# A change to a kernel

A Trainium2 kernel in raw Bass. Each change is traced through the code before it is run; then its result is given, and at the end why.

## The inputs

The reference program's inputs, by name, type and shape:

~~~text
x: float32 [6250, 512]
src: int32 [106250]
dst: int32 [106250]
edge_type_4: int32 [106250]
L0_gnn_self_W: float32 [512, 512]
L0_gnn_self_b: float32 [512]
L0_gnn_rel_W: float32 [4, 512, 512]
L0_gnn_rel_b: float32 [4, 512]
L0_gnn_ln1_w: float32 [512]
L0_gnn_ln1_b: float32 [512]
L0_gnn_W1: float32 [512, 1024]
L0_gnn_b1: float32 [1024]
L0_gnn_W2: float32 [1024, 512]
L0_gnn_b2: float32 [512]
L0_gnn_ln2_w: float32 [512]
L0_gnn_ln2_b: float32 [512]
L1_gnn_W_f: float32 [512, 4, 64]
L1_gnn_att_src_f: float32 [4, 64]
L1_gnn_att_dst_f: float32 [4, 64]
L1_gnn_bias_f: float32 [256]
L1_gnn_W_b: float32 [512, 4, 64]
L1_gnn_att_src_b: float32 [4, 64]
L1_gnn_att_dst_b: float32 [4, 64]
L1_gnn_bias_b: float32 [256]
L1_gnn_W_fuse: float32 [512, 512]
L1_gnn_b_fuse: float32 [512]
L1_gnn_bn_gamma: float32 [512]
L1_gnn_bn_beta: float32 [512]
~~~

## The kernel

This version passes the check below. Parts that the changes do not touch are left out, as marked.

~~~python
from contextlib import ExitStack
import concourse.bass as bass
from concourse import mybir
ALU = mybir.AluOpType
ACT = mybir.ActivationFunctionType
F32 = mybir.dt.float32
BF16 = mybir.dt.bfloat16
I32 = mybir.dt.int32
AX = mybir.AxisListType
P = 128
N = 6250
E = 106250
D = 512
R = 4
KD = D // P
# ... lines 16 to 19 left out
NB = (N + P - 1) // P
NPAD = NB * P
LAST = N - (NB - 1) * P
EC = 832
SG = 2
SE = SG * P
NG = (E + NB * (SE - 1)) // SE
NTILE = NG * SG
# ... lines 28 to 36 left out
TYPE_BITS = 2
LOCAL_BITS = 7
OTHER_BITS = 13
NODE_MASK = (1 << OTHER_BITS) - 1
KEY_AT = TYPE_BITS + OTHER_BITS
BASE = 3 << 28
LAST_KEY = 1.9999998807907104
PAD_NODE = NPAD - 1
COLS = 1024
TROWS = COLS // P
NTILE_UP = (NTILE + TROWS - 1) // TROWS * TROWS
NG_UP = NTILE_UP // SG
BT = 4
# ... lines 50 to 57 stand in the diff
    with eng.Fori(0, rounds) as j:
# ... lines 59 to 67 stand in the diff
def reused(k, ring):
    return not isinstance(k, int) or k >= ring
def program(nc, a):
    x, out = a["x"], a["out"]
    with ExitStack() as whole:
# ... lines 73 to 78 left out
        place_rows = [dram(f"place_rows{d}", (P * COLS + P, 1)) for d in range(2)]
        local_rows = [dram(f"local_rows{d}", (P * COLS, 1), BF16) for d in range(2)]
        fresh_rows = [dram(f"fresh_rows{d}", (P * COLS, 1)) for d in range(2)]
        names = set()
        def sems(ctx, text):
            got = []
            for n in text.split():
                assert n not in names, n
                names.add(n)
                got.append(ctx.enter_context(nc.semaphore(n)))
            return got
        def sb(ctx, name, shape, dt=F32):
            return ctx.enter_context(nc.sbuf_tensor(name, shape, dt))
# ... lines 92 to 99 stand in the diff
        group_block = sb(whole, "group_block", [P, 2, NG_UP], I32)
        recs = sb(whole, "recs", [P, 2, NTILE_UP])
# ... lines 102 to 113 stand in the diff
                    sort_and_project(nc, a, dict(locals()))
# ... lines 115 to 121 stand in the diff
                gat_edges(nc, a, dict(locals()))
            fuse(nc, a, dict(locals()))
def sort_units():
    first, second = [], []
    for d, to in ((0, first), (1, second)):
# ... lines 127 to 141 left out
def sort_plan(first_step, slot_us):
    cost = {0: 1.5, 1: 1.9, 2: 1.5}
    slots, ends, left, at = {}, [], slot_us[1], (first_step, 1)
    for n, (d, kind, q) in enumerate(sort_units()):
        for m, (stride, how) in enumerate(unit_stages(kind, q)):
            while left < cost[how] / 2:
                at = (at[0], at[1] + 1) if at[1] < R else (at[0] + 1, 0)
                left += slot_us[at[1]]
            slots.setdefault(at, []).append((n, m))
            left -= cost[how]
        ends.append(at)
# ... lines 153 to 159 stand in the diff
    with ExitStack() as ctx:
        w = room[:, 0:KD * W5].rearrange("p (k f) -> p k f", k=KD)
        bias = room[:, KD * W5:(KD + 1) * W5]
# ... lines 163 to 169 stand in the diff
        key_block = room[:, at:at + 2 * EC].rearrange("p (d c) -> p d c", d=2)
        signs = room[:, at + 2 * EC:at + 3 * EC]
        half_past = sb(ctx, "half_past", [P, NB])
# ... lines 173 to 175 left out
        missing_int = sb(ctx, "missing_int", [P, NB], I32)
# ... lines 177 to 181 left out
        xin = sb(ctx, "xinA", [P, 2, D])
        stats = sb(ctx, "statsA", [P, 2, 6])
        mv = sb(ctx, "mvA", [P, 2, 2])
        sd = sb(ctx, "sdA", [P, 2])
        rstd = sb(ctx, "rstdA", [P, 2])
        shift = sb(ctx, "shiftA", [P, 2])
# ... lines 188 to 192 left out
        (s_const, s_edge, s_bias, s_chain, s_key, s_half, s_above, s_counts, s_totals, s_padded,
         s_sort0, s_sort1, s_turned, s_back) = sems(
            ctx, "a_const a_edge a_bias a_chain a_key a_half a_above a_counts a_totals a_padded "
                 "a_sort0 a_sort1 a_turned a_back")
        (s_x0, s_x1, s_stats, s_mv, s_sd, s_rstd, s_shift, s_h, s_t, s_hT, s_o, s_copied, s_self,
         s_rel0, s_rel1, s_out0, s_out1) = sems(
            ctx, "a_x0 a_x1 a_stats a_mv a_sd a_rstd a_shift a_h a_t a_hT a_o a_copied a_self "
                 "a_rel0 a_rel1 a_out0 a_out1")
        s_w = sems(ctx, " ".join(f"a_w{i}" for i in range(R + 1)))
# ... lines 202 to 209 stand in the diff
        ops = {0: 2, 1: 4, 2: 2}
        done, held = {}, {}
        total, buf, latest = [0, 0], [1, 1], [None, None]
        before = {}
        for n, (d, kind, q) in enumerate(units):
            before[n], latest[d] = latest[d], n
            for m, (stride, how) in enumerate(unit_stages(kind, q)):
# ... lines 217 to 228 left out
        def _(pool):
            G = nc.gpsimd
            G.memset(ident[:], 0.0).then_inc(s_const, 1)
            G.memset(ones[:], 1.0).then_inc(s_const, 1)
            G.iota(row_int[:], [[P, 2]], base=0, channel_multiplier=1).then_inc(s_const, 1)
            pool.wait_ge(s_const, 3)
            G.affine_select(out=ident[:], in_=ident[:], compare_op=ALU.not_equal, fill=1.0, base=0,
                            pattern=[[-1, P]], channel_multiplier=1).then_inc(s_const, 1)
            G.iota(iota_row[:], [[1, P]], base=0, channel_multiplier=0,
                   allow_small_or_imprecise_dtypes=True).then_inc(s_const, 1)
# ... lines 239 to 255 stand in the diff
                             a["L0_gnn_rel_W"][r].rearrange("(k p) f -> p k f", p=P)).then_inc(s_w[r], 16)
            sp.dma_start(w[:, :, R * D:], a["L0_gnn_self_W"].rearrange("(k p) f -> p k f", p=P)).then_inc(s_w[R], 16)
            sp.dma_start(bias[:, 0:R * D], a["L0_gnn_rel_b"].rearrange("r f -> (r f)").partition_broadcast(P)).then_inc(s_bias, 16)
            sp.dma_start(bias[:, R * D:], a["L0_gnn_self_b"].partition_broadcast(P)).then_inc(s_bias, 16)
# ... lines 260 to 265 left out
        def _(dve):
            V = nc.vector
            chain = [0]
            def link(ins):
                chain[0] += 1
                ins.then_inc(s_chain, 1)
                dve.wait_ge(s_chain, chain[0])
            V.memset(eps_col[:], LN_EPS)
            for d in range(2):
# ... lines 275 to 280 stand in the diff
                V.tensor_copy(key_block[:, d, :], key_int).then_inc(s_key, 1)
                dve.wait_ge(s_key, d + 1)
            for d in range(2):
                link(V.tensor_scalar(key_int, edge[:, 1 - d], KEY_AT, BASE, ALU.logical_shift_left, ALU.bitwise_or))
                link(V.scalar_tensor_tensor(low, edge[:, d], float(R), edge[:, 2], ALU.mult, ALU.add))
                link(V.tensor_tensor(runs[:, d, 0, 0:EC].bitcast(I32), key_int, low, ALU.bitwise_or))
            link(V.tensor_scalar(pad_key[:], pad_key[:], KEY_AT + LOCAL_BITS, BASE, ALU.logical_shift_left, ALU.bitwise_or))
# ... lines 288 to 294 left out
            def count(d):
                dve.wait_ge(s_above, (d + 1) * NB)
                link(V.tensor_tensor(counts[:, d], above[:, d, 0:NB], above[:, d, 1:NB + 1], ALU.subtract))
                V.tensor_scalar(counts[:, d], counts[:, d], 0.5, None, ALU.mult).then_inc(s_counts, 1)
# ... lines 299 to 311 left out
            def stage(n, m):
# ... lines 313 to 317 left out
                if m == 0 and before[n] is not None:
                    dve.wait_ge(s_back, 2 * (before[n] + 1))
                elif m > 0:
                    dve.wait_ge(s_sort[d], done[n, m])
                if how == 1:
                    x = come.rearrange("p (m par two s) -> p m par two s", par=2, two=2, s=stride)
                    y = go.rearrange("p (m par two s) -> p m par two s", par=2, two=2, s=stride)
                    for par in range(2):
                        turned, kept = x[:, :, par, 1 - par, :], x[:, :, par, par, :]
                        V.scalar_tensor_tensor(y[:, :, par, 0, :], turned, -1.0, kept, ALU.mult, ALU.min).then_inc(s_sort[d], 1)
                        V.scalar_tensor_tensor(y[:, :, par, 1, :], turned, -1.0, kept, ALU.mult, ALU.max).then_inc(s_sort[d], 1)
# ... lines 329 to 331 left out
                if how == 2:
                    V.scalar_tensor_tensor(y[:, :, 0, :], x[:, :, 1, :], -1.0, x[:, :, 0, :], ALU.mult, ALU.min).then_inc(s_sort[d], 1)
                    V.scalar_tensor_tensor(y[:, :, 1, :], x[:, :, 1, :], -1.0, x[:, :, 0, :], ALU.mult, ALU.max).then_inc(s_sort[d], 1)
# ... lines 335 to 337 left out
            def tables(d):
                dve.wait_ge(s_back, 2 * (latest[d] + 1))
                bits = recs[:, d].bitcast(I32)
                if d == 0:
                    unpack(V, link, bits[:, 0:NTILE], scratch[:, 0:NTILE], flag[:, 0:NTILE], rel_idx[:], True, 0, local[:])
# ... lines 343 to 354 stand in the diff
                if 2 <= q < NB:
                    dve.wait_ge(s_rel_out[u], 8 * (q - u))
                    dve.wait_ge(s_base_out[u], 8 * (q - u))
                for i in range(R + 1):
                    if 0 <= q < NB:
# ... lines 360 to 378 stand in the diff
                        if i == 0 and k == FIRST[d]:
                            pad(d)
                    for n, m in slots.get((k, i), []):
                        stage(n, m)
            for d in range(2):
                tables(d)
        @block.scalar
        def _(act):
# ... lines 387 to 389 left out
            def count(some):
                for n in range(counted[0], min(counted[0] + some, 2 * NB)):
                    d, b = n // NB, n % NB
                    act.wait_ge(s_key, d + 1)
                    if n:
                        act.wait_ge(s_above, n)
                    S.activation(signs, key_block[:, d], ACT.Sign, bias=half_past[:, b:b + 1],
                                 accum_out=above[:, d, b + 1:b + 2]).then_inc(s_above, 1)
                counted[0] = min(counted[0] + some, 2 * NB)
            def back(n):
                d = units[n][0]
                act.wait_ge(s_turned, n + 1)
                if n == latest[d]:
                    for i in range(2):
                        S.copy(recs[:, d].rearrange("c (p j) -> c j p", j=TROWS)[:, 4 * i:4 * i + 4],
                               p_turn[:, i * 512:(i + 1) * 512].rearrange("c (j p) -> c j p", p=P)[:, :, 0:NTILE_UP // TROWS]).then_inc(s_back, 1)
# ... lines 406 to 412 stand in the diff
                    act.wait_ge(s_mv, k + 1)
                    S.activation(sd[:, u:u + 1], mv[:, u, 1:2], ACT.Sqrt, bias=eps_col[:]).then_inc(s_sd, 1)
                    act.wait_ge(s_shift, k + 1)
                    if k >= 2:
# ... lines 417 to 423 stand in the diff
                    act.wait_ge(s_t, k + 1)
# ... lines 425 to 430 stand in the diff
                    act.dma_start(g["rel_rows"].rearrange("(n r) f -> n (r f)", r=R)[q * P:(q + 1) * P],
                                  o[:, u, 0:R * D]).then_inc(s_rel_out[u], 16)
                    act.wait_ge(s_copied, q * (R + 1) + (R + 1))
                    act.dma_start(g["base_rows"][q * P:(q + 1) * P], o[:, u, R * D:]).then_inc(s_base_out[u], 16)
        @block.tensor
        def _(pe):
            T = nc.tensor
            def totals(d):
                pe.wait_ge(s_counts, d + 1)
                T.matmul(p_turn[:, d * 64:d * 64 + NB], ones[:], counts[:, d], start=True, stop=True).then_inc(s_totals, 1)
# ... lines 441 to 451 left out
            pe.wait_ge(s_const, NCONST)
            for k in range(NB + 2):
                u = k % 2
                if k < NB:
                    pe.wait_ge(s_h, k + 1)
# ... lines 457 to 482 left out
def unpack(V, link, recs, scratch, flag, idx, by_type, first, local):
    link(V.tensor_scalar(scratch, recs, KEY_AT, P - 1, ALU.logical_shift_right, ALU.bitwise_and))
    link(V.tensor_copy(local, scratch))
    link(V.tensor_scalar(scratch, recs, TYPE_BITS, NODE_MASK, ALU.logical_shift_right, ALU.bitwise_and))
    link(V.tensor_scalar(flag, scratch, float(N) - 0.5, float(P), ALU.is_ge, ALU.mult))
    link(V.tensor_tensor(local, local, flag, ALU.add))
    if by_type:
        link(V.tensor_scalar(idx, recs, NODE_MASK * R + R - 1, None, ALU.bitwise_and))
        link(V.tensor_scalar(idx, idx, float(NPAD * R - 1), None, ALU.min))
    else:
        link(V.tensor_scalar(idx, scratch, float(NPAD - 1), float(first), ALU.min, ALU.add))
def relational_edges(nc, a, g):
    acc, group_block = g["acc"], g["group_block"]
    ones, iota_row = g["ones"], g["iota_row"]
    sb, ps, sems = g["sb"], g["ps"], g["sems"]
    RING, RP = 4, 2
    W1 = D + 1
    with ExitStack() as ctx:
        rel_idx, local = g["rel_idx"], g["local"]
        stage = sb(ctx, "stageB", [P, RING, SG], I32)
# ... lines 503 to 520 stand in the diff
            sp.dma_start(g["w2"][:], a["L0_gnn_W2"].rearrange("(k p) f -> p k f", p=P)).then_inc(g["s_node_w"], 16)
            for d, t in enumerate("fb"):
                sp.dma_start(g["wg"][:, :, d * H * C:(d + 1) * H * C],
                             a["L1_gnn_W_" + t].rearrange("(k p) h c -> p k (h c)", p=P)).then_inc(g["s_node_w"], 16)
            def flat(rows, first):
                return rows[first:first + P * COLS].rearrange("(p c) o -> p (c o)", p=P)
            sp.wait_ge(s_sentinel, 1)
# ... lines 528 to 541 stand in the diff
            def step(k, u, r):
# ... lines 543 to 548 stand in the diff
            def step(k, u, r):
                pool.wait_ge(s_stage, k + 1)
                pool.nop(nofuse=True)
                if reused(k, RING):
                    pool.wait_ge(s_sum, k - (RING - 1))
                    pool.nop(nofuse=True)
                for j in range(SG):
                    nc.gpsimd.indirect_dma_start(
                        out=rows[u][j][:], out_offset=None, in_=g["rel_rows"],
                        in_offset=bass.IndirectOffsetOnAxis(ap=stage[:, u, j:j + 1], axis=0)).then_inc(s_rows[u], 16)
            run_steps(pool, NG, RING, 0, step)
        @block.vector
# ... lines 561 to 597 stand in the diff
                if live(k, NG):
                    if reused(k, RP):
                        dve.wait_ge(s_sum, k - 1)
                    for j in range(SG):
                        V.tensor_scalar(hot[:, u % RP, j], iota_row[:], local[:, bass.ds(k * SG + j, 1)], None,
# ... lines 603 to 613 stand in the diff
            def step(k, u, r):
                v = u % RP
                pe.wait_ge(s_hot, k * SG + SG)
                if reused(k, RP):
                    pe.wait_ge(s_add, k)
                pe.wait_ge(s_rows[u], r * (16 * SG) + 16 * SG)
                for j in range(SG):
                    T.matmul(p_sum[:, v, 0:D], hot[:, v, j], rows[u][j][:], start=(j == 0), stop=(j == SG - 1))
                    m = T.matmul(p_sum[:, v, D:W1], hot[:, v, j], ones[:, 0:1], start=(j == 0), stop=(j == SG - 1))
                m.then_inc(s_sum, 1)
            run_steps(pe, NG, RING, 0, step)
def relational_nodes(nc, a, g):
    acc, ident, eps_col = g["acc"], g["ident"], g["eps_col"]
    sb, ps, sems = g["sb"], g["ps"], g["sems"]
    W1C = D + 1
    W16 = 4 * H
    RING = 4
    with ExitStack() as ctx:
# ... lines 632 to 635 left out
        xin = sb(ctx, "xinC", [P, RING, D])
# ... lines 637 to 645 left out
        stats = sb(ctx, "statsC", [P, 3, 6])
        mv = sb(ctx, "mvC", [P, 3, 2])
        sd = sb(ctx, "sdC", [P, 3])
        rstd = sb(ctx, "rstdC", [P, 3])
        shift = sb(ctx, "shiftC", [P, 3])
# ... lines 651 to 656 left out
        s_w, s_set, s_wa, s_chain = sems(ctx, "c_w c_set c_wa c_chain")
# ... lines 658 to 667 left out
        def _(sp):
# ... lines 669 to 675 left out
            def step(k, u, r):
                if reused(k, RING):
                    sp.wait_ge(s_z, k - (RING - 1))
                sp.dma_start(xin[:, u], x_rows(a["x"], k)).then_inc(s_in[u], 16)
                sp.dma_start(y[:, u], x_rows(g["base_rows"], k)).then_inc(s_in[u], 16)
            run_steps(sp, NB, RING, 0, step)
        @block.vector
        def _(dve):
            V = nc.vector
            chain = [0]
            def link(ins):
                chain[0] += 1
                ins.then_inc(s_chain, 1)
                dve.wait_ge(s_chain, chain[0])
# ... lines 690 to 706 left out
            def norm(src, i, k, s_mv, s_sd, own, first):
                own(V.bn_stats(stats[:, i], src), k, first)
                dve.nop(nofuse=True)
                V.bn_aggr(mv[:, i], stats[:, i]).then_inc(s_mv, 1)
                dve.wait_ge(s_sd, k + 1)
                own(V.reciprocal(rstd[:, i:i + 1], sd[:, i:i + 1]), k, first + 1)
                own(V.scalar_tensor_tensor(shift[:, i:i + 1], mv[:, i, 0:1], -1.0, rstd[:, i:i + 1],
                                           ALU.mult, ALU.mult), k, first + 2)
            def step(k, u, r):
# ... lines 716 to 756 left out
        def _(act):
# ... lines 758 to 760 left out
            def step(k, u, r):
# ... lines 762 to 814 left out
        def _(pe):
# ... lines 816 to 819 left out
            def step(k, u, r):
# ... lines 821 to 865 left out
            run_steps(pe, NB, RING, 2, step)
def gat_scores(nc, a, g):
# ... lines 868 to 876 stand in the diff
        block = ctx.enter_context(nc.Block())
        @block.sync
        def _(sp):
            for d in range(2):
                firsts = g["place_rows"][d][1:1 + NBATCH * BE].rearrange("(k e) o -> o k e", e=BE)[:, :, 0]
                sp.dma_start(g["first"][d * H:(d + 1) * H], firsts.broadcast_to([H, NBATCH]),
                             allow_slow_non_contiguous=True).then_inc(s_first, 16)
        @block.gpsimd
        def _(pool):
            nc.gpsimd.memset(parts[:], 0.0).then_inc(s_zero, 1)
        @block.vector
        def _(dve):
            V = nc.vector
            chain = [0]
            def link(ins):
                chain[0] += 1
                ins.then_inc(s_chain, 1)
                dve.wait_ge(s_chain, chain[0])
            dve.wait_ge(s_zero, 1)
            link(V.tensor_copy(rest[:], aD[:]))
            for i in range(PARTS):
                for d in range(2):
# ... lines 899 to 912 stand in the diff
    sb, ps, sems = g["sb"], g["ps"], g["sems"]
    RING, R2 = 5, 2
    UNROLL = RING * R2
# ... lines 916 to 923 left out
    with ExitStack() as ctx:
        stage = sb(ctx, "stageE", [P, RING, TB], I32)
        rows = [sb(ctx, f"rowsE{i}", [P, TB, ROW]) for i in range(RING)]
        place = sb(ctx, "placeE", [P, R2, 2 * BE], BF16)
# ... lines 928 to 945 left out
        (s_stage, s_hotT, s_hot, s_e, s_scaled, s_leaky, s_ahead, s_top, s_diff, s_drop, s_kept, s_carried, s_change, s_c,
         s_factor, s_w, s_weight, s_local, s_msg, s_msg_act, s_sum, s_add, s_set) = sems(
            ctx, "e_stage e_hotT e_hot e_e e_scaled e_leaky e_ahead e_top e_diff e_drop e_kept e_carried e_change e_c "
                 "e_factor e_w e_weight e_local e_msg e_msg_act e_sum e_add e_set")
        s_rows = sems(ctx, " ".join(f"e_rows{i}" for i in range(RING)))
        s_place, s_fresh = sems(ctx, "e_place0 e_place1"), sems(ctx, "e_fresh0 e_fresh1")
        block = ctx.enter_context(nc.Block())
        @block.gpsimd
        def _(pool):
            def step(k, u, r):
                u5 = u % RING
                pool.wait_ge(s_stage, k + 1)
                pool.nop(nofuse=True)
                for n, i in enumerate(ORDER):
                    if reused(k, RING):
                        pool.wait_ge(s_sum, (k - RING) * GB + (n + 1))
                        pool.nop(nofuse=True)
                    for t in range(i * SG, i * SG + SG):
# ... lines 964 to 970 stand in the diff
                v = u % R2
                if reused(k, R2):
                    sp.wait_ge(s_hotT, k - 1)
                    sp.nop(nofuse=True)
                for d in range(2):
                    sp.dma_start(place[:, v, d * BE:(d + 1) * BE],
                                 g["local_rows"][d][bass.ds(k * BE, BE)].rearrange("e o -> (o e)").partition_broadcast(P)).then_inc(s_place[v], 16)
                if reused(k, R2):
                    sp.wait_ge(s_top, k - 1)
                    sp.nop(nofuse=True)
# ... lines 981 to 987 stand in the diff
            AHEAD = 3
            def copy_index(k, u, r):
                if reused(k, RING):
                    act.wait_ge(s_rows[u % RING], r * (UNROLL // RING * 16 * TB) + u // RING * (16 * TB))
                S.copy(stage[:, u % RING].rearrange("p (d j) -> p d j", d=2), idx[:, :, bass.ds(k * BT, BT)]).then_inc(s_stage, 1)
            def step(k, u, r):
                if live(k, NBATCH):
                    copy_index(k, u, r)
                if live(k - AHEAD, NBATCH):
                    q, v = k - AHEAD, (u - AHEAD) % R2
                    act.wait_ge(s_e, q + 1)
                    if reused(q, 1):
                        act.wait_ge(s_leaky, q)
                    S.mul(scaled[:], p_e[0:H2, v], SLOPE).then_inc(s_scaled, 1)
                if live(k - AHEAD - 1, NBATCH):
                    q, v, w = k - AHEAD - 1, (u - AHEAD - 1) % R2, (u - AHEAD - 1) % RING
                    act.wait_ge(s_w, q + 1)
                    if reused(q, R2):
                        act.wait_ge(s_msg, q - 1)
                        act.wait_ge(s_msg_act, (q - 1) * (BT * H))
                    S.activation(p_weight, p_w, ACT.Exp).then_inc(s_local, 1)
                    S.activation(weight[:, v].rearrange("p j c -> p (j c)"), p_w, ACT.Exp).then_inc(s_weight, 1)
                    S.copy(p_local.rearrange("p (d j) -> p d j", d=2), local[:, :, bass.ds(q * BT, BT)]).then_inc(s_local, 1)
                    act.wait_ge(s_weight, q + 1)
                    act.nop(nofuse=True)
                    for j in range(BT):
                        for h in range(H):
                            at = rows[w][:, BT + j, h * HW:(h + 1) * HW]
                            S.activation(at, at, ACT.Copy, scale=weight[:, v, j, H + h:H + h + 1]).then_inc(s_msg_act, 1)
                if live(k - AHEAD, NBATCH):
                    q, v = k - AHEAD, (u - AHEAD) % R2
                    act.wait_ge(s_drop, q + 1)
# ... lines 1020 to 1026 stand in the diff
            V.memset(top[:], NEVER).then_inc(s_set, 1)
            PIECE = (2 * NB * TW + PIECES - 1) // PIECES
            dve.wait_ge(s_set, 1)
            eye = ident[0:H2, 0:H2]
            def make_hotT(k, u, r):
                v = u % R2
                dve.wait_ge(s_place[v], r * (UNROLL // R2 * 32) + u // R2 * 32 + 32)
                if reused(k, R2):
                    dve.wait_ge(s_e, k - 1)
                V.tensor_scalar(hotT[:, v], place[:, v], part_col[:], None, ALU.is_equal).then_inc(s_hotT, 1)
# ... lines 1037 to 1039 left out
            def gather_sums(f, v, blocks):
                n0 = PIECES
                for n, i in enumerate(ORDER):
                    d, b = i // 2, blocks[n]
                    dve.wait_ge(s_sum, f * GB + (n + 1))
                    if i % 2 == 0:
                        if n == 0:
                            dve.wait_ge(s_add, f * EACH + PIECES)
                            dve.wait_ge(s_factor, f + 1)
                        for h in range(H):
                            at = acc[:, bass.ds(b * TW + h * HW, HW)]
                            V.scalar_tensor_tensor(at, at, factor[:, v, d * H + h:d * H + h + 1], p_s[:, i, h * HW:(h + 1) * HW],
                                                   ALU.mult, ALU.add).then_inc(s_add, 1)
# ... lines 1053 to 1056 left out
            def step(k, u, r):
# ... lines 1058 to 1067 left out
                if live(k - 1, NBATCH):
# ... lines 1069 to 1080 left out
                    V.tensor_tensor_scan(top[:, v][:, ::-1], fresh[:, v, 1:BE + 1][:, ::-1], p_ahead[0:H2, 0:BE][:, ::-1], NEVER,
                                         ALU.add, ALU.max).then_inc(s_top, 1)
# ... lines 1083 to 1085 left out
                    if reused(q, R2):
                        dve.wait_ge(s_w, q - 1)
                    V.tensor_tensor(e[:, v], p_e[0:H2, v], top[:, v], ALU.subtract).then_inc(s_diff, 1)
                if live(k - 2, NBATCH):
# ... lines 1090 to 1092 left out
                    dve.wait_ge(s_local, 2 * q + 2)
                    V.tensor_tensor(hot[:, v], iota_row[:].unsqueeze(1).broadcast_to([P, TB, P]),
                                    p_local.unsqueeze(2).broadcast_to([P, TB, P]), ALU.is_equal).then_inc(s_hot, 1)
                if live(k - 3, NBATCH):
                    blocks = [block_of(k - 3, 0), block_of(k - 3, 1)]
                if live(k - 2, NBATCH):
                    q, v, w = k - 2, u % R2, (u - 2) % RING
                    at = rows[w][:, 0:BT, 0:TW].rearrange("p j (h c) -> p j h c", h=H)
                    V.tensor_tensor(at, at, p_weight.rearrange("p (j c) -> p j c", j=BT)[:, :, 0:H].unsqueeze(3).broadcast_to([P, BT, H, HW]), ALU.mult).then_inc(s_msg, 1)
                if live(k - 3, NBATCH):
                    blocks += [block_of(k - 3, 2), block_of(k - 3, 3)]
                if live(k - 2, NBATCH):
                    q, v = k - 2, u % R2
                    dve.wait_ge(s_c, q + 1)
                    if reused(q, R2):
                        dve.wait_ge(s_add, (q - 1) * EACH + PIECES)
# ... lines 1109 to 1115 stand in the diff
            def block_of(q, n):
                return pe.value_load(group_block[0:1, n % 2, bass.ds(q * 2 + n // 2, 1)], min_val=0, max_val=2 * NB - 1)
            def step(k, u, r):
                blocks = []
                if live(k - 3, NBATCH):
# ... lines 1121 to 1123 left out
                for n, i in enumerate(ORDER):
                    if live(k - 3, NBATCH):
# ... lines 1126 to 1129 left out
                        if reused(q, 1):
                            pe.wait_ge(s_add, (q - 1) * EACH + n0 + ADDS[n])
# ... lines 1132 to 1137 left out
                if live(k, NBATCH):
# ... lines 1139 to 1147 left out
                    pe.wait_ge(s_rows[u5], r * (UNROLL // RING * 16 * TB) + u // RING * (16 * TB) + 16 * TB)
# ... lines 1149 to 1153 left out
                if live(k - 1, NBATCH):
# ... lines 1155 to 1160 left out
                    pe.wait_ge(s_diff, q + 1)
                    pe.nop(nofuse=True)
                    for j in range(BT):
# ... lines 1164 to 1170 stand in the diff
    HC = H * C
    GB = 4
    GN = GB * P
    NFULL = (NB + GB - 1) // GB
    RING = 5
    sides = acc[:, 0:2 * NB * TW].rearrange("p (d w) -> p d w", d=2)
    heads = acc[:, 0:2 * NB * TW].rearrange("p (d j c) -> p d j c", d=2, c=HW)
    groups = [range(i * GB, min((i + 1) * GB, NB)) for i in range(NFULL)]
    with ExitStack() as ctx:
# ... lines 1180 to 1185 left out
        stats = sb(ctx, "statsF", [P, KD, NFULL, 6])
        mv = sb(ctx, "mvF", [P, KD, 2])
        scale = sb(ctx, "scaleF", [P, KD])
        shift = sb(ctx, "shiftF", [P, KD])
# ... lines 1190 to 1192 left out
        (s_vec, s_w, s_vecT, s_cols, s_inv, s_comb, s_t, s_combT, s_f, s_fused, s_stats, s_mv, s_sd,
         s_chain, s_scale, s_shift, s_z, s_zT, s_y) = sems(
            ctx, "f_vec f_w f_vecT f_cols f_inv f_comb f_t f_combT f_f f_fused f_stats f_mv f_sd "
                 "f_chain f_scale f_shift f_z f_zT f_y")
        s_mid = sems(ctx, " ".join(f"f_mid{i}" for i in range(RING)))
# ... lines 1198 to 1222 left out
            def link(ins):
                chain[0] += 1
                ins.then_inc(s_chain, 1)
                dve.wait_ge(s_chain, chain[0])
# ... lines 1227 to 1338 left out
    for name, fill in (("src", NPAD), ("dst", NPAD), ("edge_type_4", 0)):
# ... lines 1340 to 1353 left out
~~~

## The check

Each version is built for the chip and then run in the instruction-level simulator with its race detector on. The run must end, and the outputs must be finite and agree with the reference within bounds. A version can fail by a data race, a semaphore race, a deadlock, NaN or inf, wrong values, a read of memory that it has not written, or a refusal by the build. The simulator fills memory that was never written with NaN and refuses most reads of bytes that still belong to an earlier tile.

## Change 1, to the kernel above

~~~diff
--- before.py
+++ after.py
@@ -50,8 +50,8 @@
 BE = BT * P
 NBATCH = NTILE_UP // BT
 NEVER = -3.0e38
-def run_steps(eng, total, unroll, lag, step):
-    lead = 1 + (lag + unroll - 1) // unroll
+def run_steps(eng, total, unroll, lag, step, least=0):
+    lead = max(least, 1 + (lag + unroll - 1) // unroll)
     for k in range(lead * unroll):
         step(k, k % unroll, k // unroll)
     rounds = total // unroll - lead
@@ -59,9 +59,6 @@
         for u in range(unroll):
             step(j * unroll + (lead * unroll + u), u, j + lead)
     for k in range(unroll * (rounds + lead), total + lag):
-        step(k, k % unroll, k // unroll)
-def all_steps(total, unroll, lag, step):
-    for k in range(total + lag):
         step(k, k % unroll, k // unroll)
 def live(k, total):
     return not isinstance(k, int) or 0 <= k < total
@@ -92,8 +89,6 @@
         def ps(ctx, name, shape, dt=F32):
             return ctx.enter_context(nc.psum_tensor(name, shape, dt))
         ident = sb(whole, "ident", [P, P])
-        ones = sb(whole, "ones", [P, P])
-        ones_last = sb(whole, "ones_last", [P, P])
         iota_row = sb(whole, "iota_row", [P, P])
         part_col = sb(whole, "part_col", [P, 1])
         eps_col = sb(whole, "eps_col", [P, 1])
@@ -102,12 +97,15 @@
         aD = sb(whole, "aD", [P, 2, NB, H])
         with ExitStack() as sums:
             acc = sb(sums, "acc", [P, NB * 2 * TW])
+            node_room = sb(sums, "node_room", [P, COLS])
+            node_local = node_room[:].bitcast(BF16)[:, 0:2 * NTILE_UP].rearrange("p (d c) -> p d c", d=2)
             with ExitStack() as layer0:
                 w1 = sb(layer0, "w1C", [P, KD, FF])
                 w2 = sb(layer0, "w2C", [P, KF, D])
                 wg = sb(layer0, "wgC", [P, KD, D])
                 (s_node_w,) = sems(layer0, "node_w")
                 with ExitStack() as tables:
+                    ones = sb(tables, "ones", [P, P])
                     rel_idx = sb(tables, "rel_idx", [P, NTILE], I32)
                     local = sb(tables, "local0", [P, NTILE])
                     in_order = sb(tables, "in_order", [P, 2, COLS])
@@ -115,7 +113,6 @@
                     relational_edges(nc, a, dict(locals()))
                 relational_nodes(nc, a, dict(locals()))
             with ExitStack() as attention:
-                local = sb(attention, "local", [P, 2, NTILE_UP])
                 parts = sb(attention, "parts", [P, 2, NB, PARTS, 2 * H], BF16)
                 first = sb(attention, "first", [2 * H, NBATCH])
                 gat_scores(nc, a, dict(locals()))
@@ -153,7 +150,7 @@
     return slots, ends
 def sort_and_project(nc, a, g):
     ident, ones, iota_row, eps_col = g["ident"], g["ones"], g["iota_row"], g["eps_col"]
-    ones_last, group_block, part_col, in_order = g["ones_last"], g["group_block"], g["part_col"], g["in_order"]
+    group_block, part_col, in_order = g["group_block"], g["part_col"], g["in_order"]
     recs, rel_idx, local, room = g["recs"], g["rel_idx"], g["local"], g["acc"]
     sb, ps, sems = g["sb"], g["ps"], g["sems"]
     W5 = (R + 1) * D
@@ -163,7 +160,7 @@
         o = room[:, (KD + 1) * W5:(KD + 3) * W5].rearrange("p (v f) -> p v f", v=2)
         runs = room[:, (KD + 3) * W5:(KD + 3) * W5 + 4 * COLS].rearrange("p (d b c) -> p d b c", d=2, b=2)
         edge = sb(ctx, "edge", [P, 3, EC], I32)
-        scratch = sb(ctx, "scratchA", [P, NTILE_UP], I32)
+        scratch = g["node_room"][:, 0:NTILE_UP].bitcast(I32)
         flag = sb(ctx, "flagA", [P, NTILE_UP])
         key_int, low = scratch[:, 0:EC], flag[:, 0:EC].bitcast(I32)
         at = (KD + 3) * W5 + 4 * COLS
@@ -202,8 +199,8 @@
         s_sort = [s_sort0, s_sort1]
         s_x = [s_x0, s_x1]
         s_rel_out, s_base_out = [s_rel0, s_rel1], [s_out0, s_out1]
-        NCONST = 9
-        FIRST, PER_STEP, BURST = [6, 12], 9, 10
+        NCONST = 8
+        FIRST, PER_STEP = [6, 12], 12
         units = sort_units()
         slots, ends = sort_plan(FIRST[0], [0.7, 2.45, 2.45, 2.45, 2.45])
         assert min(at for at, got in slots.items() if any(units[n][0] for n, _ in got)) >= (FIRST[1], 1)
@@ -239,17 +236,15 @@
             G.iota(pad_key[:], [[1, NB], [0, 2]], base=0, channel_multiplier=0).then_inc(s_const, 1)
             for d in range(2):
                 G.memset(runs[:, d, 0, EC:COLS], LAST_KEY).then_inc(s_const, 1)
-            G.affine_select(out=ones_last[:], in_=ones[:], compare_op=ALU.is_ge, fill=0.0, base=LAST - 1,
-                            pattern=[[0, P]], channel_multiplier=-1).then_inc(s_const, 1)
         @block.sync
         def _(sp):
-            for i, name in enumerate(("src", "dst", "edge_type_4")):
-                sp.dma_start(edge[:, i], a[name]).then_inc(s_edge, 16)
             def load(k):
                 if k >= 2:
                     sp.wait_ge(s_h, k - 1)
                 sp.dma_start(xin[:, k % 2], x_rows(a["x"], k)).then_inc(s_x[k % 2], 16)
             load(0)
+            for i, name in enumerate(("src", "dst", "edge_type_4")):
+                sp.dma_start(edge[:, i], a[name]).then_inc(s_edge, 16)
             load(1)
             for r in range(R):
                 sp.dma_start(w[:, :, r * D:(r + 1) * D],
@@ -275,6 +270,21 @@
                 V.memset(above[:, d, 0:1], float(EC)).then_inc(s_half, 1)
             dve.wait_ge(s_const, NCONST)
             V.tensor_scalar(half_past[:], iota_row[:, 0:NB], -1.0, -0.5, ALU.mult, ALU.add).then_inc(s_half, 1)
+            def norm(k):
+                u = k % 2
+                dve.wait_ge(s_x[u], k // 2 * 16 + 16)
+                V.bn_stats(stats[:, u], xin[:, u]).then_inc(s_stats, 1)
+                dve.wait_ge(s_stats, k + 1)
+                if k >= 2:
+                    dve.wait_ge(s_h, k - 1)
+                dve.nop(nofuse=True)
+                V.bn_aggr(mv[:, u], stats[:, u]).then_inc(s_mv, 1)
+                dve.wait_ge(s_sd, k + 1)
+                V.reciprocal(rstd[:, u:u + 1], sd[:, u:u + 1]).then_inc(s_rstd, 1)
+                dve.wait_ge(s_rstd, k + 1)
+                V.scalar_tensor_tensor(shift[:, u:u + 1], mv[:, u, 0:1], -1.0, rstd[:, u:u + 1],
+                                       ALU.mult, ALU.mult).then_inc(s_shift, 1)
+            norm(0)
             dve.wait_ge(s_edge, 48)
             for d in range(2):
                 link(V.tensor_scalar(key_int, edge[:, 1 - d], LOCAL_BITS, None, ALU.logical_shift_right))
@@ -343,12 +353,6 @@
                 link(V.tensor_scalar(scratch[:, 0:NG_UP], bits.rearrange("p (g s) -> p g s", s=SG)[:, :, 0],
                                      KEY_AT + LOCAL_BITS, 63, ALU.logical_shift_right, ALU.bitwise_and))
                 link(V.tensor_scalar(group_block[:, d], scratch[:, 0:NG_UP], float(NB - 1), float(d * NB), ALU.min, ALU.add))
-            for i in range(R + 1):
-                dve.wait_ge(s_w[i], 16)
-            for c in range(KD):
-                own = w[:, c, R * D + c * P:R * D + (c + 1) * P]
-                V.tensor_tensor(own, own, ident[:], ALU.add).then_inc(s_self, 1)
-            dve.wait_ge(s_bias, 32)
             last = max(slots)
             for k in range(max(NB + 2, last[0] + 1)):
                 q, u = k - 2, k % 2
@@ -360,19 +364,14 @@
                         dve.wait_ge(s_o, q * (R + 1) + (i + 1))
                         V.tensor_tensor(o[:, u, i * D:(i + 1) * D], p_o[:, i], bias[:, i * D:(i + 1) * D],
                                         ALU.add).then_inc(s_copied, 1)
-                    if i == 0 and k < NB:
-                        dve.wait_ge(s_x[u], k // 2 * 16 + 16)
-                        V.bn_stats(stats[:, u], xin[:, u]).then_inc(s_stats, 1)
-                        dve.wait_ge(s_stats, k + 1)
-                        if k >= 2:
-                            dve.wait_ge(s_h, k - 1)
-                        dve.nop(nofuse=True)
-                        V.bn_aggr(mv[:, u], stats[:, u]).then_inc(s_mv, 1)
-                        dve.wait_ge(s_sd, k + 1)
-                        V.reciprocal(rstd[:, u:u + 1], sd[:, u:u + 1]).then_inc(s_rstd, 1)
-                        dve.wait_ge(s_rstd, k + 1)
-                        V.scalar_tensor_tensor(shift[:, u:u + 1], mv[:, u, 0:1], -1.0, rstd[:, u:u + 1],
-                                               ALU.mult, ALU.mult).then_inc(s_shift, 1)
+                    if i == 0 and 0 < k < NB:
+                        norm(k)
+                    if i == 0 and k == 1:
+                        dve.wait_ge(s_w[R], 16)
+                        for c in range(KD):
+                            own = w[:, c, R * D + c * P:R * D + (c + 1) * P]
+                            V.tensor_tensor(own, own, ident[:], ALU.add).then_inc(s_self, 1)
+                        dve.wait_ge(s_bias, 32)
                     for d in range(2):
                         if i == 1 and k == FIRST[d] - 1:
                             count(d)
@@ -406,7 +405,6 @@
                 else:
                     for i in range(2):
                         S.copy(runs[:, d, 1 - held[n], i * 512:(i + 1) * 512], p_turn[:, i * 512:(i + 1) * 512]).then_inc(s_back, 1)
-            count(BURST)
             for k in range(NB + 3):
                 u = k % 2
                 if k < NB:
@@ -417,7 +415,6 @@
                         act.wait_ge(s_t, k - 1)
                     S.activation(h[:, u], xin[:, u], ACT.Relu, scale=rstd[:, u:u + 1],
                                  bias=shift[:, u:u + 1]).then_inc(s_h, 1)
-                    count(PER_STEP)
                 for n in back_at.get(k, []):
                     back(n)
                 if k < NB:
@@ -425,6 +422,7 @@
                     if k >= 2:
                         act.wait_ge(s_o, (k - 1) * (R + 1))
                     S.copy(hT[:, u], p_t[:]).then_inc(s_hT, 1)
+                    count(PER_STEP)
                 if 0 <= k - 2 < NB:
                     q = k - 2
                     act.wait_ge(s_copied, q * (R + 1) + R)
@@ -503,18 +501,24 @@
         rows = [[sb(ctx, f"rowsB{i}{j}", [P, D]) for j in range(SG)] for i in range(RING)]
         hot = sb(ctx, "hotB", [P, RP, SG, P])
         p_sum = ps(ctx, "p_sumB", [P, RP, 1024])
+        p_zero = ps(ctx, "p_zeroB", [P, 512])
         in_order = g["in_order"]
         part_int = sb(ctx, "part_intB", [P, COLS], I32)
-        flag = sb(ctx, "flagB", [P, COLS])
+        flag = part_int[:].bitcast(F32)
         place = sb(ctx, "placeB", [P, COLS])
-        place_bf = sb(ctx, "place_bfB", [P, 2, COLS], BF16)
-        before = [sb(ctx, "beforeB", [P, COLS]), flag]
+        place_bf = sb(ctx, "place_bfB", [P, COLS], BF16)
+        before = [g["node_room"][:], place[:]]
         sentinel = sb(ctx, "sentinelB", [1, P])
         s_hot, s_sum, s_add, s_stage = sems(ctx, "b_hot b_sum b_add b_stage")
+        s_clear, s_zeroed = sems(ctx, "b_clear b_zeroed")
         s_chain, s_sentinel, s_place, s_placed, s_before, s_fresh, s_local, s_strips = sems(
             ctx, "b_chain b_sentinel b_place b_placed b_before b_fresh b_local b_strips")
         s_rows = sems(ctx, " ".join(f"b_rows{i}" for i in range(RING)))
+        HALF = 24 * 512
+        REST = NB * W1 - 2 * HALF
         block = ctx.enter_context(nc.Block())
+        def half(i):
+            return acc[:, i * HALF:(i + 1) * HALF].rearrange("p (n c) -> p n c", c=512)
         @block.sync
         def _(sp):
             sp.dma_start(g["w1"][:], a["L0_gnn_W1"].rearrange("(k p) f -> p k f", p=P)).then_inc(g["s_node_w"], 16)
@@ -528,14 +532,14 @@
             for d in range(2):
                 sp.dma_start(g["place_rows"][d][0:1].rearrange("e o -> o e"), sentinel[:, 0:1]).then_inc(s_placed, 16)
                 sp.wait_ge(s_local, d + 1)
-                sp.dma_start(flat(g["local_rows"][d], 0), place_bf[:, d]).then_inc(s_strips, 16)
+                sp.dma_start(flat(g["local_rows"][d], 0), place_bf[:]).then_inc(s_strips, 16)
                 sp.wait_ge(s_place, d + 1)
                 sp.dma_start(flat(g["place_rows"][d], 1), in_order[:, d]).then_inc(s_placed, 16)
                 sp.wait_ge(s_placed, 32 * (d + 1))
-                sp.dma_start(before[d][:], flat(g["place_rows"][d], 0)).then_inc(s_before, 16)
+                sp.dma_start(before[d], flat(g["place_rows"][d], 0)).then_inc(s_before, 16)
             for d in range(2):
                 sp.wait_ge(s_fresh, d + 1)
-                sp.dma_start(flat(g["fresh_rows"][d], 0), before[d][:]).then_inc(s_strips, 16)
+                sp.dma_start(flat(g["fresh_rows"][d], 0), before[d]).then_inc(s_strips, 16)
             sp.wait_ge(s_strips, 64)
         @block.scalar
         def _(act):
@@ -543,6 +547,10 @@
                 if reused(k, RING):
                     act.wait_ge(s_rows[u], r * (16 * SG))
                 nc.scalar.copy(stage[:, u], rel_idx[:, bass.ds(k * SG, SG)]).then_inc(s_stage, 1)
+                if isinstance(k, int) and k == RING - 1:
+                    act.wait_ge(s_zeroed, 1)
+                    nc.scalar.copy(half(1), p_zero[:].unsqueeze(1).broadcast_to([P, HALF // 512, 512])).then_inc(s_clear, 1)
+                    nc.scalar.copy(acc[:, 2 * HALF:NB * W1], p_zero[:, 0:1].broadcast_to([P, REST])).then_inc(s_clear, 1)
             run_steps(act, NG, RING, 0, step)
         @block.gpsimd
         def _(pool):
@@ -561,37 +569,61 @@
         def _(dve):
             V = nc.vector
             V.memset(sentinel[:], -1.0).then_inc(s_sentinel, 1)
-            V.memset(acc[:, 0:NB * W1], 0.0).then_inc(s_add, 1)
+            V.memset(p_zero[:], 0.0).then_inc(s_zeroed, 1)
+            dve.wait_ge(s_zeroed, 1)
+            V.tensor_copy(half(0), p_zero[:].unsqueeze(1).broadcast_to([P, HALF // 512, 512])).then_inc(s_add, 1)
             chain = [0]
             def link(ins):
                 chain[0] += 1
                 ins.then_inc(s_chain, 1)
                 dve.wait_ge(s_chain, chain[0])
-            def locals_of(d):
-                bits = in_order[:, d].bitcast(I32)
-                link(V.tensor_scalar(part_int[:], bits, KEY_AT, P - 1, ALU.logical_shift_right, ALU.bitwise_and))
-                link(V.tensor_copy(place[:], part_int[:]))
-                link(V.tensor_scalar(part_int[:], bits, TYPE_BITS, NODE_MASK, ALU.logical_shift_right, ALU.bitwise_and))
-                link(V.tensor_scalar(flag[:], part_int[:], float(N) - 0.5, float(P), ALU.is_ge, ALU.mult))
-            def places_of(d):
-                bits = in_order[:, d].bitcast(I32)
-                link(V.tensor_tensor(place[:], place[:], flag[:], ALU.add))
-                V.tensor_copy(place_bf[:, d], place[:]).then_inc(s_local, 1)
-                link(V.tensor_scalar(part_int[:], bits, KEY_AT + LOCAL_BITS, 63, ALU.logical_shift_right, ALU.bitwise_and))
-                V.scalar_tensor_tensor(in_order[:, d], part_int[:], float(2 * P), place[:], ALU.mult, ALU.add).then_inc(s_place, 1)
-                dve.wait_ge(s_place, d + 1)
-            def fresh_of(d):
-                dve.wait_ge(s_before, 16 * (d + 1))
-                dve.wait_ge(s_place, d + 1)
-                link(V.tensor_tensor(before[d][:], in_order[:, d], before[d][:], ALU.not_equal))
-                V.tensor_scalar(before[d][:], before[d][:], NEVER, None, ALU.mult).then_inc(s_fresh, 1)
             def strips(k):
-                if k in (1, 3):
-                    locals_of(k // 2)
-                if k in (2, 4):
-                    places_of(k // 2 - 1)
-                if k in (5, 7):
-                    fresh_of(k // 2 - 2)
+                d, n = (k - 8) // 8, (k - 8) % 8
+                if 0 <= d < 2:
+                    bits = in_order[:, d].bitcast(I32)
+                    if n == 0:
+                        link(V.tensor_scalar(part_int[:], bits, KEY_AT, P - 1, ALU.logical_shift_right, ALU.bitwise_and))
+                    if n == 1:
+                        link(V.tensor_copy(place[:], part_int[:]))
+                    if n == 2:
+                        link(V.tensor_scalar(part_int[:], bits, TYPE_BITS, NODE_MASK, ALU.logical_shift_right, ALU.bitwise_and))
+                    if n == 3:
+                        link(V.tensor_scalar(flag, part_int[:], float(N) - 0.5, float(P), ALU.is_ge, ALU.mult))
+                    if n == 4:
+                        link(V.tensor_tensor(place[:], place[:], flag, ALU.add))
+                    if n == 5:
+                        if d:
+                            dve.wait_ge(s_strips, 16)
+                        V.tensor_copy(place_bf[:], place[:]).then_inc(s_local, 1)
+                    if n == 6:
+                        link(V.tensor_scalar(part_int[:], bits, KEY_AT + LOCAL_BITS, 63, ALU.logical_shift_right, ALU.bitwise_and))
+                    if n == 7:
+                        V.scalar_tensor_tensor(in_order[:, d], part_int[:], float(2 * P), place[:], ALU.mult, ALU.add).then_inc(s_place, 1)
+                        dve.wait_ge(s_place, d + 1)
+                if k == 36:
+                    dve.wait_ge(s_strips, 64)
+                d, n = (k - 36) // 6, (k - 36) % 6
+                if 0 <= d < 2:
+                    recs, scratch, mark, node = g["recs"][:, d].bitcast(I32), part_int[:, 0:NTILE_UP], place[:, 0:NTILE_UP], g["node_local"][:, d]
+                    if n == 0:
+                        link(V.tensor_scalar(scratch, recs, KEY_AT, P - 1, ALU.logical_shift_right, ALU.bitwise_and))
+                    if n == 1:
+                        link(V.tensor_copy(node, scratch))
+                    if n == 2:
+                        link(V.tensor_scalar(scratch, recs, TYPE_BITS, NODE_MASK, ALU.logical_shift_right, ALU.bitwise_and))
+                    if n == 3:
+                        link(V.tensor_scalar(mark, scratch, float(N) - 0.5, float(P), ALU.is_ge, ALU.mult))
+                    if n == 4:
+                        link(V.tensor_tensor(node, node, mark, ALU.add))
+                    if n == 5:
+                        link(V.tensor_scalar(recs, scratch, float(NPAD - 1), float(d * NPAD), ALU.min, ALU.add))
+                d = (k - 26) // 2
+                if d in (0, 1) and k % 2 == 0:
+                    dve.wait_ge(s_before, 16 * (d + 1))
+                    dve.wait_ge(s_place, d + 1)
+                    link(V.tensor_tensor(before[d], in_order[:, d], before[d], ALU.not_equal))
+                if d in (0, 1) and k % 2 == 1:
+                    V.tensor_scalar(before[d], before[d], NEVER, None, ALU.mult).then_inc(s_fresh, 1)
             def step(k, u, r):
                 if isinstance(k, int):
                     strips(k)
@@ -603,11 +635,13 @@
                                         ALU.is_equal).then_inc(s_hot, 1)
                 if live(k - 1, NG):
                     b = dve.value_load(group_block[0:1, 0, bass.ds(k - 1, 1)], min_val=0, max_val=NB - 1)
+                    if isinstance(k, int) and k == 1:
+                        dve.wait_ge(s_clear, 2)
                     dve.wait_ge(s_sum, k)
                     dve.wait_ge(s_add, k)
                     at = acc[:, bass.ds(b * W1, W1)]
                     V.tensor_tensor(at, at, p_sum[:, (u + 1) % RP, 0:W1], ALU.add).then_inc(s_add, 1)
-            run_steps(dve, NG, RING, 1, step)
+            run_steps(dve, NG, RING, 1, step, 13)
         @block.tensor
         def _(pe):
             T = nc.tensor
@@ -868,9 +902,6 @@
     aD, parts = g["aD"], g["parts"]
     sb, sems = g["sb"], g["sems"]
     with ExitStack() as ctx:
-        bits = g["recs"][:].bitcast(I32)
-        scratch = sb(ctx, "scratchD", [P, NTILE_UP], I32)
-        flag = sb(ctx, "flagD", [P, NTILE_UP])
         rest = sb(ctx, "restD", [P, 2, NB, H])
         first_int = sb(ctx, "first_intD", [2 * H, NBATCH], I32)
         s_chain, s_first, s_zero = sems(ctx, "d_chain d_first d_zero")
@@ -899,14 +930,12 @@
                     link(V.tensor_copy(parts[:, d, :, i, d * H:(d + 1) * H], rest[:, d]))
                     if i < PARTS - 1:
                         link(V.tensor_tensor(rest[:, d], rest[:, d], parts[:, d, :, i, d * H:(d + 1) * H], ALU.subtract))
-            for d in range(2):
-                unpack(V, link, bits[:, d], scratch[:], flag[:], bits[:, d], False, d * NPAD, g["local"][:, d])
             dve.wait_ge(s_first, 32)
             link(V.tensor_copy(first_int[:], g["first"][:]))
             link(V.tensor_scalar(first_int[:], first_int[:], 2 * P - 1, None, ALU.bitwise_and))
             link(V.tensor_copy(g["first"][:], first_int[:]))
 def gat_edges(nc, a, g):
-    acc, local, parts, first = g["acc"], g["local"], g["parts"], g["first"]
+    acc, local, parts, first = g["acc"], g["node_local"], g["parts"], g["first"]
     idx = g["recs"][:].bitcast(I32)
     group_block = g["group_block"]
     ident, iota_row, part_col = g["ident"], g["iota_row"], g["part_col"]
@@ -964,7 +993,7 @@
                         nc.gpsimd.indirect_dma_start(
                             out=rows[u5][:, t], out_offset=None, in_=g["gat_rows"],
                             in_offset=bass.IndirectOffsetOnAxis(ap=stage[:, u5, t:t + 1], axis=0)).then_inc(s_rows[u5], 16)
-            all_steps(NBATCH, UNROLL, 0, step)
+            run_steps(pool, NBATCH, UNROLL, 0, step)
         @block.sync
         def _(sp):
             def step(k, u, r):
@@ -981,7 +1010,7 @@
                 for d in range(2):
                     sp.dma_start(fresh[d * H:(d + 1) * H, v],
                                  g["fresh_rows"][d][bass.ds(k * BE, BE + 1)].rearrange("e o -> (o e)").partition_broadcast(H)).then_inc(s_fresh[v], 16)
-            all_steps(NBATCH, UNROLL, 0, step)
+            run_steps(sp, NBATCH, UNROLL, 0, step)
         @block.scalar
         def _(act):
             S = nc.scalar
@@ -1020,7 +1049,7 @@
                     if reused(q, R2):
                         act.wait_ge(s_change, q - 1)
                     S.activation(kept[:, v:v + 1], drop[:, v:v + 1], ACT.Exp).then_inc(s_kept, 1)
-            all_steps(NBATCH, UNROLL, AHEAD + 1, step)
+            run_steps(act, NBATCH, UNROLL, AHEAD + 1, step)
         @block.vector
         def _(dve):
             V = nc.vector
@@ -1109,7 +1138,7 @@
                     V.tensor_scalar(factor[:, v], p_c, 1.0, None, ALU.add).then_inc(s_factor, 1)
                 if live(k - 3, NBATCH):
                     gather_sums(k - 3, (u - 3) % R2, blocks)
-            all_steps(NBATCH, UNROLL, 3, step)
+            run_steps(dve, NBATCH, UNROLL, 3, step)
         @block.tensor
         def _(pe):
             T = nc.tensor
@@ -1164,7 +1193,7 @@
                         t = T.transpose(p_w[:, j * H2:(j + 1) * H2], e[:, v, j * P:(j + 1) * P], ident[0:H2, 0:H2])
                     t.then_inc(s_w, 1)
             parts_flat = parts[:].rearrange("p d b i c -> p (d b i c)")
-            all_steps(NBATCH, UNROLL, 3, step)
+            run_steps(pe, NBATCH, UNROLL, 3, step)
 def fuse(nc, a, g):
     acc, ident, eps_col = g["acc"], g["ident"], g["eps_col"]
     sb, ps, sems = g["sb"], g["ps"], g["sems"]
~~~

### Trace

1. Hunks in order.
- `run_steps` gains `least`; `all_steps` is removed.
- `ones_last` goes. `ones` moves to the `tables` stack. `node_room` [P,1024] F32 and its BF16 view `node_local` are new. The attention `local` goes.
- Sort: `scratch` is `node_room[:, 0:928]`; `NCONST` 8; `PER_STEP` 12; `BURST` removed; `load(0)` goes ahead of the edge loads; `norm(k)` is split out with `norm(0)` early; the self-weight add moves to k == 1; Scalar's `count` follows the `hT` copy.
- Edges: `p_zero` (one bank), `flag` aliases `part_int`, `before = [node_room, place]`, a single `place_bf`, `s_clear`, `s_zeroed`, acc cleared by two engines, `strips` spread over k = 8..47, `least` 13.
- `gat_scores` loses its unpack. `gat_edges` reads `node_local` and all its engines use `run_steps`.

2. Constants. NG = 118745 // 256 = 463, NTILE = 926, NTILE_UP = 928, NG_UP = 464, NB = 49, NBATCH = 232. `node_local` needs 2*928 = 1856 bf16 of 2048. `scratch[:, 0:EC]` needs 832 of 928. Both fit.

3. `NCONST`: memset ident, memset ones, iota row_int, affine_select, iota_row, pad_key, two `runs` memsets. That makes 8, so the wait is met exactly.

4. Can early `norm(0)` deadlock? It waits `s_x[0]` 16 (sp issues `load(0)` first, with no wait) and `s_sd` 1. Scalar's k = 0 work starts with `s_mv` 1, no longer behind a `count` that needs `s_key`. DVE then makes the keys. Scalar's later `count` waits `s_key` 1, reachable without further Scalar work. `norm(1)` needs Scalar k = 1, which follows 12 counts over d = 0 only. No cycle.

5. Is the counting early enough? DVE waits `s_above` 49 at k = 5, i = 1. Scalar has 60 after its k = 4, and that count precedes its `s_copied` wait for q = 2. For d = 1 the need is 98 at k = 11; Scalar reaches 98 at its k = 8 (9*12 = 108, capped). Both waits resolve.

6. Removed waits: DVE used to wait `s_w[0..R]`; now only `s_w[R]`, which covers the columns `R * D:` it modifies. The relation weights are read by PE in lines left out. The semaphores are separate per r, but PE's waits cannot be read. The bias wait of 32 comes at k = 1, and bias is first read at k = 2 (q = 0). On DVE's side the bytes are covered; PE's side stays unseen.

7. Clearing acc: HALF = 12288, 2*HALF = 24576, NB*W1 = 49*513 = 25137, REST = 561. `half(0)`, `half(1)` and the rest tile the range with no gap. DVE incs `s_add` to 1. Scalar incs `s_clear` twice at its k = 3, before any `reused` wait (RING = 4). DVE at k = 1 waits `s_clear` 2, `s_sum` 1, `s_add` 1, then updates acc. Every write is ordered before the first add, and Scalar needs only `s_zeroed` from DVE, so no deadlock.

8. Do DVE and Scalar collide on `p_zero`? After `s_zeroed` = 1, DVE streams 12288 elements from the bank, about 12.8 us, while Scalar reaches its copy after four small stage copies. Nothing orders the two readers. The Trainium skill's PSUM page says that read against read by two engines in one bank and quadrant collides on hardware. The verdict here, though, depends on the simulator's detector. Both accesses only read, so no bytes conflict, and neither value can change. If that detector checks banks for read pairs, this is certain to trip; it remains the main doubt.

9. Operands: both engines may read PSUM, the outputs are fp32 SBUF, and zero-step source dims are used. The skill lists a free-dim limit of 4K (PSUM) for ScalarE; the source spans only 512 elements, though it iterates 12288. Whether the limit counts iterations is not said. PSUM holds p_sum's 4 banks plus one.

10. `strips`, d = 0 at k = 8..15, d = 1 at 16..23. k = 11 turns `part_int` into `flag` in place, same 4-byte elements; k = 12 consumes it; k = 14 rewrites `part_int`. `place_bf` is rewritten at k = 21 after `s_strips` 16. Can another DMA supply that 16? The second local DMA needs `s_local` 2, which this copy gives, and the fresh DMAs come later on sp. Only the first DMA can.

11. `before[1]` is `place`. Its DMA follows `s_place` 2, incremented by the k = 23 instruction, the last reader of `place`. `before[0]` is `node_room`, whose sort use ended with the previous block. k = 26 and 28 wait `s_before` 16 and 32.

12. Could `s_before` 16 be met partly by the second DMA? The skill's DMA page warns that such a shared count can mislead when both are in flight. The first can be issued soon after k = 15; the second needs `s_place` 2 (k = 23) plus a completed round through `s_placed` 64. The removed `fresh_of(0)` also waited 16 after `s_place` 2, so this shared count is not newly made, and the gap is now wider.

13. k = 36 waits `s_strips` 64: two local and two fresh DMAs, all four. Fresh increments come at k = 27 and 29, so it is reachable. Only then are `part_int`, `place` and `node_room` reused. `least` = 13 gives 52 integer steps, covering k = 47. Rounds are 115 - 13 = 102; the tail is 460..463, where the `strips` ranges are inactive.

14. Node unpack: `scratch` keeps the masked node id through n = 5, `mark` goes to `place`, and `node` reaches at most 127 + 128 = 255, exact in bf16. `recs` is finally min'ed and offset as in the removed `unpack`. Scalar reads bf16 into `p_local`. Equality with the iota survives the format.

15. GAT loops: 232 // 10 = 23. Pool and sync: lead 1, 22 rounds, tail 230..231. Act (lag 4), DVE and PE (lag 3): lead 2, 21 rounds. For k = 20 + 10j + u, r = j + 2. `s_rows` wait is 256r + 128(u // 5), which equals 128 * (k // 5), and the slots mod 5 and 2 are invariant under 10. `s_place`: 160r + 32(u // 2) + 32 is right too. For k = 20, q = 16 and 17, so every `reused` is true as it should be. The lagged `s_fresh` wait and the clearing pieces are left out.

16. Space: tables and attention shrink. `relational_nodes` grows by 4096 - 1024 = 3072 bytes; its total cannot be formed. `ones` is not fetched by any printed function after `tables` closes.

17. Weighing: no printed line gives a certain failure. The riskiest new access is the simultaneous `p_zero` read. `s_zeroed` orders both readers after the write and no byte is written again, so a detector of conflicting accesses should accept it. Behind that stand PE's unseen weight waits and the space in `relational_nodes`. The forecast is a pass.

Verdict before the run: it passes the check (chance of passing: 69 in 100).

### Result

The version failed with a data race.

~~~text
PsumBankConflict: PSUM bank conflict (core 0): Activation READ(p_zeroB) and the earlier DVE READ(p_zeroB) both use PSUM bank 4, partitions 0-31, and nothing orders them: the earlier instruction is DVE instruction #1173 and engine Activation is only synchronized with DVE instructions through #1172.
Prior Instruction I-5427 : DVE TensorCopy wait:S[b_zeroed]>=1 out=[dt.float32@acc_set:[[25480, 128], [1, 12288]]] in=[dt.float32@p_zeroB_set:[[512, 128], [0, 24], [1, 512]]]  update:S[b_add]++1
Current Instruction I-5232 : ACT TensorCopy wait:S[b_zeroed]>=1 out=[dt.float32@acc_set+12288:[[25480, 128], [1, 12288]]] in=[dt.float32@p_zeroB_set:[[512, 128], [0, 24], [1, 512]]]  update:S[b_clear]++1
~~~

## Trying a fix

Step 8 found this pair and wrongly dismissed it: Scalar's read of `p_zeroB` in bank 4 is ordered only through DVE #1172, the memset, not #1173, the `half(0)` copy. A repair needs order or separate banks; a second bank keeps both clears concurrent.

~~~diff
--- before.py
+++ after.py
@@ -502,5 +502,5 @@
         hot = sb(ctx, "hotB", [P, RP, SG, P])
         p_sum = ps(ctx, "p_sumB", [P, RP, 1024])
-        p_zero = ps(ctx, "p_zeroB", [P, 512])
+        p_zero = ps(ctx, "p_zeroB", [P, 2, 512])
         in_order = g["in_order"]
         part_int = sb(ctx, "part_intB", [P, COLS], I32)
@@ -550,6 +550,6 @@
                 if isinstance(k, int) and k == RING - 1:
                     act.wait_ge(s_zeroed, 1)
-                    nc.scalar.copy(half(1), p_zero[:].unsqueeze(1).broadcast_to([P, HALF // 512, 512])).then_inc(s_clear, 1)
-                    nc.scalar.copy(acc[:, 2 * HALF:NB * W1], p_zero[:, 0:1].broadcast_to([P, REST])).then_inc(s_clear, 1)
+                    nc.scalar.copy(half(1), p_zero[:, 1].unsqueeze(1).broadcast_to([P, HALF // 512, 512])).then_inc(s_clear, 1)
+                    nc.scalar.copy(acc[:, 2 * HALF:NB * W1], p_zero[:, 1, 0:1].broadcast_to([P, REST])).then_inc(s_clear, 1)
             run_steps(act, NG, RING, 0, step)
         @block.gpsimd
@@ -572,5 +572,5 @@
             V.memset(p_zero[:], 0.0).then_inc(s_zeroed, 1)
             dve.wait_ge(s_zeroed, 1)
-            V.tensor_copy(half(0), p_zero[:].unsqueeze(1).broadcast_to([P, HALF // 512, 512])).then_inc(s_add, 1)
+            V.tensor_copy(half(0), p_zero[:, 0].unsqueeze(1).broadcast_to([P, HALF // 512, 512])).then_inc(s_add, 1)
             chain = [0]
             def link(ins):
~~~

DVE now reads bank 4 while both Scalar copies read bank 5. The one memset fills both banks, and `s_zeroed` orders it before every reader. `p_sum` takes four banks and `p_zero` two, six of eight. No semaphore count changes. What remains is a fault hidden behind this stop: the shared count `s_before`, PE's unseen weight waits, or the later loops. The shared count `s_before` is older than the change, so a pass is more likely. Chance of passing: 77 in 100.

The patched version passed the check.

The pass confirms that separate banks remove the conflict; the version was not run on a chip. Two sentences before the run are inexact. Step 8 did not dismiss the pair: it kept it as the main doubt, and step 17 dismissed it. Order and separate banks are also not the only repairs, since a clear that reads no PSUM, such as the earlier `V.memset`, has no such conflict. The patch cures the fault: DVE reads `p_zero[:, 0]`, Scalar `p_zero[:, 1]`. It gives up one more PSUM bank, and the two clears still need no order between them.

## Why change 1 failed

The rule that decides is on the Trainium skill's PSUM page: two engines may not be in one bank and 32-partition quadrant at once, two reads included. The earlier kernel was safe because one DVE `V.memset` cleared `acc` and no engine read PSUM for it.

A chip would be harmed too if the copies overlap (not run): the page reports `PSUM_COLLISION` with status 1004 for such a pair of reads. The page's substituted values, from a later column of the same stream, would here still be zero, so the error status is the surer harm.

The trace in hindsight. Step 8 found the pair and the rule, and kept it as "the main doubt", but argued that "no bytes conflict, and neither value can change". It left open whether the detector checks banks for read pairs; step 17 then assumed that only conflicting bytes count, which the check's wording does not say. That neither value can change does not follow from both accesses being reads, since the page reports that colliding readers mostly get wrong data; it holds here only because the contents are all zero. Step 17's "no printed line gives a certain failure" is false as well, because the printed lines sufficed: one 2 KiB bank, one shared `s_zeroed` wait, and `s_add` as the only signal that the DVE copy itself gives, on which Scalar does not wait.

To carry over. When two of TensorE, VectorE and ScalarE use PSUM, check that their accesses, reads and writes alike, lie in different banks or 32-partition quadrants or are ordered by a semaphore; being read-only does not excuse a pair.
